# A change to a kernel

A Trainium2 kernel in raw Bass. Each change is traced through the code before it is run; then its result is given, and at the end why.

## The inputs

From the reference program:

~~~python
kernel_name = 'mk_macaron_d1_jaxref_r8_5af665'
~~~

The reference program's inputs, by name, type and shape:

~~~text
L0_attn_x: float32 [4, 512, 128]
L0_attn_Wq: float32 [128, 128]
L0_attn_bq: float32 [128]
L0_attn_Wk: float32 [128, 128]
L0_attn_bk: float32 [128]
L0_attn_Wv: float32 [128, 128]
L0_attn_bv: float32 [128]
L0_attn_Wp: float32 [128, 128]
L0_attn_bp: float32 [128]
L0_attn_Wo: float32 [128, 128]
L0_attn_bo: float32 [128]
L0_attn_u: float32 [1, 16, 1, 8]
L0_attn_v: float32 [1, 16, 1, 8]
L0_ffn_ln1_g: float32 [128]
L0_ffn_ln1_b: float32 [128]
L0_ffn_w1: float32 [512, 128]
L0_ffn_b1: float32 [512]
L0_ffn_ln2_g: float32 [512]
L0_ffn_ln2_b: float32 [512]
L0_ffn_w2: float32 [128, 512]
L0_ffn_b2: float32 [128]
~~~

## The kernel

This version passes the check below. Parts that the changes do not touch are left out, as marked.

~~~python
from contextlib import ExitStack
import numpy as np
import concourse.bass as bass
from concourse import mybir
F32 = mybir.dt.float32
F16 = mybir.dt.float16
U32 = mybir.dt.uint32
ALU = mybir.AluOpType
ACT = mybir.ActivationFunctionType
AX = mybir.AxisListType
B, S, D = 4, 512, 128
H, HP = 16, 8
HID = 512
NT = B * S // 128
HC = HID // 128
NI = 8
NQ = S // 4 // NI
NG = S // NI
KB = S // 32
EPS = 1e-5
SCALE = float(HP) ** -0.5
NP = NQ // 2
ZW = 2 * S - NI
ZB0 = S - NI + 2
STEPS = (27, 22)
TURN_STEPS = ({1: 1, 4: 2, 8: 3}, {0: 1, 3: 2, 6: 3})
XHAT1_STEPS = {12: 0, 16: 1, 19: 2, 22: 3}
TURN1_STEPS = {14: 0, 18: 1, 20: 2, 23: 3}
QK_STEPS = {17: 0, 20: 1, 22: 2, 24: 3}
QK_BANKS = ((0, 1), (0, 1), (4, 5), (0, 1))
VW = S + S // NI
V_GROUPS = 4 * B
V_EARLY = 6
LOADS_EVEN = 11
LOADS_ODD = 9
LOADS_POOL = 13
EARLY = 2 * HP
LOADS = 17
ZR = ZW - ZB0
def macaron_kernel(nc, ins, out):
    x_d, w12_d, vectors_d, rows_d, wqkv_d, wo_d, wp_emb_d, ident_d = ins
    qs_dram = nc.dram_tensor("qs_scratch", (D, 2, B, VW), F16, kind="Internal").ap()
    qc_dram = nc.dram_tensor("qc_scratch", (H, B, 2, HP, 2, S), F16, kind="Internal").ap()
    kc_dram = nc.dram_tensor("kc_scratch", (H, B, 2, HP, 2, S), F16, kind="Internal").ap()
    z_dram = nc.dram_tensor("z_scratch", (D, 2, 4, 2 * S), F16, kind="Internal").ap()
    at_dram = nc.dram_tensor("attn_scratch", (H, HP, 16, 128), F32, kind="Internal").ap()
    with ExitStack() as ctx:
        def sb(name, shape, dt=F32):
            return ctx.enter_context(nc.sbuf_tensor(name, shape, dt))
        def sem(name):
            return ctx.enter_context(nc.semaphore(name))
        x = sb("x", [128, NT, D])
        xT = sb("xT", [128, B * S])
        xh = sb("xh", [128, 4, D])
        ident = sb("ident", [128, 128])
        ones = sb("ones", [128, 128])
        w1T = sb("w1T", [128, HID], F16)
        w2c = sb("w2c", [128, HC, D + 1])
        mean16 = sb("mean16", [128, 1], F16)
        half_const = sb("half_const", [128, D])
        rows = sb("rows", [128, 2, D])
        wo_sb = sb("wo_sb", [128, D])
        vectors = sb("vectors", [128, 20])
        cols = sb("cols", [128, 32])
        minus_half = sb("minus_half", [128, 8])
        stat = sb("stat", [128, 4, 6])
        mv = sb("mv", [128, NT, 2])
        rs = sb("rs", [128, NT])
        gmean = sb("gmean", [128, NT])
        gvar = sb("gvar", [128, NT])
        grs = sb("grs", [128, NT])
        stage_q = sb("stage_q", [128, 2, B * NI, 2, NG], F16)
# ... lines 73 to 76 left out
        negmax = sb("negmax", [128, 8])
        rowsum = sb("rowsum", [128, H * NQ])
        pT = sb("pT", [128, 2, NQ, S])
        v_rep = sb("v_rep", [128, B * KB, D])
        v_diag = sb("v_diag", [128, 2, B * KB, 4, HP])
        sqsum = sb("sqsum", [128, 512])
        o_sb = sb("o_sb", [128, 2, 128])
        pairs = [ctx.enter_context(nc.psum_tensor(f"pair{i}", [128, 2, 512], F32)) for i in range(4)]
        ps = [pairs[i // 2][:, i % 2, :] for i in range(8)]
        pTf = pT[:, :, :, :].rearrange("p a q s -> p (a q s)")
        wq_sb, wk_sb, wv_sb, wp_sb = (pTf[:, 128 * n:128 * n + 128] for n in range(4))
        embT = pTf[:, 512:1024]
        wq_s = pTf[:, 2048:2176]
        w2g = pTf[:, 2176:2688].rearrange("p (c n) -> p c n", c=HC)
        w2b = pTf[:, 2688:3200].rearrange("p (c n) -> p c n", c=HC)
        pf = pTf[:, 3584:4096]
        half = pTf[:, 10240:14336].bitcast(F16).rearrange("p (a n) -> p a n", a=4)
        uh, ul, kh, kl = (half[:, n, :] for n in range(4))
        VQ = 2 * (14336 - 8192)
        vl = pTf[:, 8192:8192 + B * VW // 2].bitcast(F16).rearrange("p (b n) -> p b n", b=B)
        vh = pTf[:, 14336:14336 + B * VW // 2].bitcast(F16).rearrange("p (b n) -> p b n", b=B)
        k_full = pTf[:, 9344:9344 + S]
        zs = pTf[:, 10240:12288].bitcast(F16).rearrange("p (a n) -> p a n", a=4)
        w1_sb = pTf[:, 14336:14848].rearrange("p (c n) -> p c n", c=HC)
        w2_sb = pTf[:, 14848:15360]
        tern = pTf[:, 15360:16384].rearrange("p (a n) -> p a n", a=2)
        tmp_t = pTf[:, 4096:5120].rearrange("p (a n) -> p a n", a=2)
        vrf = v_rep[:, :, :].rearrange("p a n -> p (a n)")
        xT_high, xT_low = (vrf[:, n:n + 1024].bitcast(F16) for n in (0, 1024))
# ... lines 106 to 108 left out
        attnT = xT[:, :]
        rec = pTf[:, 2048:2304]
        rec_tokens = pTf[:, 2560:3584].rearrange("p (a n) -> p a n", a=2)
        recx = pTf[:, 4096:6144].rearrange("p (q h e) -> p q h e", q=NQ, h=H)
        g1c, lb1c, bqc, uc, vc, bkc, bpc = (vectors[:, n:n + 1] for n in range(7))
        g2c, lb2c, b1c = (vectors[:, n:n + HC] for n in (7, 11, 15))
# ... lines 115 to 121 left out
        minus_pivot = cols[:, 17:18]
        x_in = [sem(f"x_in{b}") for b in range(B)]
        w_in = sem("w_in")
        vectors_in = sem("vectors_in")
        rows_in = sem("rows_in")
        pos_weights_in = sem("pos_weights_in")
        ident_in = sem("ident_in")
        qkv_weights_in = sem("qkv_weights_in")
        wo_in = sem("wo_in")
        step_ready = sem("step_ready")
        half_step_ready = sem("half_step_ready")
        gelu_b1_ready = sem("gelu_b1_ready")
        pivot_summed = sem("pivot_summed")
        pivot_ready = sem("pivot_ready")
        wq_scaled = sem("wq_scaled")
        ones_set = sem("ones_set")
        wsum_ready = sem("wsum_ready")
        wtotal_ready = sem("wtotal_ready")
        dve_step = sem("dve_step")
# ... lines 141 to 163 left out
        v_mm = sem("v_mm")
# ... lines 165 to 170 left out
        v_copied = [sem("v_copied_even"), sem("v_copied_odd")]
# ... lines 172 to 186 left out
        probs_ready = sem("probs_ready")
        pT_ready = sem("pT_ready")
# ... lines 189 to 202 left out
        def x_made(eng, f, t):
            if f == 0:
                eng.wait_ge(x_in[t // 4], 16)
            elif f == 1:
                eng.wait_ge(ff[0]["x_new"], t + 1)
            else:
                eng.wait_ge(x_attn, t // 4 + 1)
        block = ctx.enter_context(nc.Block())
        def sums(m):
            g, c = divmod(m, HC)
            return (HC - 1) * g + max(c, 1)
        def moments(g):
            return pairs[1 + g % 2]
        def out_tile(t):
            return moments(t // 4)[:, t % 4 // 2, t % 2 * (D + 1):(t % 2 + 1) * (D + 1)]
        def v_bank(n):
            return 2 + n % 2 if n < V_EARLY else 2 + (n - V_EARLY) % 4
        def v_groups(step):
            early = [k + 1 for k in QK_STEPS if QK_STEPS[k] < B - 1]
            if step in early:
                return range(2 * early.index(step), 2 * early.index(step) + 2)
            return range(V_EARLY, V_GROUPS) if step - 1 in QK_STEPS else ()
        def score_pair(n):
            return pairs[(0, 1, 3)[n % 3]]
        def slot_before(h, n):
            return h * NP + (n - 2) if n >= 3 else h * NP + ((6, 7, 5)[n] + 1 - NP)
        def v_tiles(n):
            return v_rep[:, 4 * n:4 * n + 4, :].rearrange("p a n -> p (a n)")
        SQ0 = 2 * (D + 1) + 2
        def ln_bank(f, g):
            return 6 + g % 2
        def by_row(n, dst, src):
            if n == 0:
                return (dst.rearrange("p (j i g) -> p j i g", j=4, i=NI),
                        src.rearrange("p (j g i) -> p j i g", j=4, i=NI))
            return dst.rearrange("p (i g) -> p i g", i=NI), src.rearrange("p (g i) -> p i g", i=NI)
        def stage_content(eng, h, par, b, done):
            rows32 = qc_dram.rearrange("h b a p d n -> h b (a p d) n")[h][b]
            dst = stage_c[32 * b:32 * b + 32, par, :].rearrange("r (j b m) -> r j b m", j=4, b=B)[:, :, b]
            eng.dma_start(dst, rows32.rearrange("r (j m) -> r j m", j=4)).then_inc(done, 16)
        def stage_keys(eng, h, par, done):
            eng.dma_start(stage_k[:, par, :], kc_dram.rearrange("h b a p d n -> h (b a p d) n")[h]).then_inc(done, 16)
        def first_keys(eng, b, done):
            c = slice(b * S, (b + 1) * S)
            for a in range(2):
                r = 32 * b + 16 * a
                eng.dma_start(stage_k[r:r + 16, 0, :], rep_ap(half[0:HP, 2 + a, c], [(0, 2), (1, S)]))\
                    .then_inc(done, 16)
        def stage_queries(eng, h, par, done, rows_i=range(NI)):
            q_rows = qs_dram.rearrange("(h p) t b n -> h (p t) b n", p=HP)[h]
            for ii in rows_i:
                i = NI - 1 - ii
                dst = stage_q[16 * ii:16 * ii + 16, par, :, :, :].rearrange("r (b i) k g -> r b i (k g)", b=B)[:, :, i]
                eng.dma_start(dst, q_rows[:, :, i * NG:(i + 2) * NG]).then_inc(done, 16)
        def write_queries(eng, b, r, done):
            eng.dma_start(qs_dram[r, :, b, :], rep_ap(vl[r, b, :], [(VQ, 2), (1, VW)])).then_inc(done, 16)
        def write_content(eng, b, h0, h1, done):
            c = slice(b * S, (b + 1) * S)
            for a in range(2):
                eng.dma_start(qc_dram[h0:h1, b, a].rearrange("h p d n -> h (p d n)"), half[HP * h0:HP * h1, 0:2, c])\
                    .then_inc(done, 16)
        def write_keys(eng, b):
            c = slice(b * S, (b + 1) * S)
            for a in range(2):
                eng.dma_start(kc_dram[:, b, a].rearrange("h p d n -> h (p d n)"),
                              rep_ap(half[:, 2 + a, c], [(0, 2), (1, S)])).then_inc(k_out, 16)
        def rep_ap(view, dims):
            return bass.AP(view.tensor, view.offset, [list(view.ap[0])] + [list(d) for d in dims])
        @block.sync
        def _(sp):
            xv = x_d.rearrange("b (t p) d -> b p t d", p=128)
            for b in range(B):
                sp.dma_start(x[:, 4 * b:4 * b + 4, :], xv[b]).then_inc(x_in[b], 16)
            sp.dma_start(pTf[:, 384:1024], wp_emb_d).then_inc(pos_weights_in, 16)
            sp.dma_start(pTf[:, 0:384], wqkv_d).then_inc(qkv_weights_in, 16)
            sp.dma_start(wo_sb[:, :], wo_d).then_inc(wo_in, 16)
            sp.wait_ge(pos_split, 2)
            for t in range(2):
                sp.dma_start(z_dram[:, t, :, :], zs).then_inc(z_out, 16)
            def stage_pos(h, par):
                z_rows = z_dram.rearrange("(h p) t k n -> h (p t) k n", p=HP)[h]
                for low in range(2):
                    for kind, lo, at, n in ((low, 0, 0, S), (2 + low, ZB0, S, ZR)):
                        zr = z_rows[:, kind, :]
                        src = bass.AP(zr.tensor, zr.offset + lo, [[1, NI]] + [list(zr.ap[0])] + [[1, n]])
                        sp.dma_start(stage_z[:, par, low, at:at + n], src).then_inc(staged[par], 16)
# ... lines 289 to 322 left out
            def stage(h, par):
                stage_pos(h, par)
                for b in range(B):
                    stage_content(sp, h, par, b, staged[par])
                stage_keys(sp, h, par, staged[par])
                stage_queries(sp, h, par, staged[par])
            sp.wait_ge(scores_ready, NP)
            stage(2, 0)
            def send_o(h, par):
                sp.wait_ge(o_ready, h + 1)
                sp.dma_start(at_dram[h].rearrange("p j n -> j p n"),
                             o_sb[:, par, :]).then_inc(o_out[par], 16)
# ... lines 335 to 342 left out
            def read_o(h):
                sp.dma_start(attnT[HP * h:HP * h + HP, :], at_dram[h]).then_inc(attn_in, 16)
# ... lines 345 to 360 left out
        def _(pool):
# ... lines 362 to 369 left out
            nc.gpsimd.memset(v_diag[:, 0, :, :, :], 0.0).then_inc(v_diag_zero, 1)
            def ln_rstd(f, g, groups=1):
                s = ln[f]
                tiles = slice(4 * g, 4 * (g + groups))
                var, r = mv[:, tiles, 1], rs[:, tiles]
                pool.wait_ge(s["mean"], tiles.stop)
                m, a = (1.0, EPS) if f == 1 else (1 + EPS, EPS * EPS)
                nc.gpsimd.tensor_scalar(r, var, m, a, ALU.mult, ALU.add).then_inc(s["rstd0_"], groups)
                pool.wait_ge(s["rstd0_"], g + groups)
                nc.gpsimd.tensor_tensor(r, r, minus_half[:, 0:4 * groups], ALU.pow).then_inc(s["rstd"], groups)
            def ln_low(f, g):
                s = ln[f]
                c = slice(g * 512, (g + 1) * 512)
                pool.wait_ge(s["xT"], 2 * g + 2)
                nc.gpsimd.tensor_tensor(xT_low[:, c], xT[:, c], xT_high[:, c], ALU.subtract)\
                    .then_inc(s["xT_low"], 1)
            def ffn(f):
                s = ff[f]
                for n in range(STEPS[f]):
                    if n in TURN_STEPS[f] and (f == 0 or n):
                        ln_low(2 * f, TURN_STEPS[f][n])
                    if n in (1, 3) and f == 0:
                        ln_rstd(2 * f, (1, 3).index(n) + 2)
                    g = (n - 2) // 4
                    if n % 4 == 2 and g < B:
                        pool.wait_ge(ln[2 * f]["xhat"], 4 * g + 4)
                        if n == 2 and f == 0:
                            pool.wait_ge(const_ready, 1)
                        part = x[:, 4 * g:4 * g + 4, :]
                        nc.gpsimd.tensor_tensor(part, part, rep_ap(half_const[:, :], [(0, 4), (1, D)]), ALU.add)\
                            .then_inc(s["x_const"], 1)
                    g = (n - 8) // 4
                    if n % 4 == 0 and 0 <= g < B:
                        r, v = grs[:, 4 * g:4 * g + 4], gvar[:, 4 * g:4 * g + 4]
                        pool.wait_ge(s["gvar"], g + 1)
                        nc.gpsimd.tensor_scalar(r, v, 0.0, EPS, ALU.max, ALU.add).then_inc(s["gvar_eps"], 1)
                        pool.wait_ge(s["gvar_eps"], g + 1)
                        nc.gpsimd.tensor_tensor(r, r, minus_half[:, 0:4], ALU.pow).then_inc(s["grstd"], 1)
                    if f == 1:
                        continue
                    if n % 4 == 1 and 0 <= (n - 9) // 4 < B:
                        ln_rstd(1, (n - 9) // 4)
                    if n - 1 in QK_STEPS:
                        b = QK_STEPS[n - 1]
                        pool.wait_ge(q_split, 2 * b + 1)
                        nc.gpsimd.tensor_copy(vl[:, b, S:VW], vl[:, b, 1:NG + 1]).then_inc(v_extended, 1)
                        nc.gpsimd.tensor_copy(vh[:, b, S:VW], vh[:, b, 1:NG + 1]).then_inc(v_extended, 1)
                        if b < B - 1:
                            c = slice(b * S, (b + 1) * S)
                            pool.wait_ge(k_high, 2 * b + 2)
                            nc.gpsimd.tensor_tensor(kl[:, c], k_full, kh[:, c], ALU.subtract).then_inc(k_split, 1)
                        if b < B - 1:
                            pool.wait_ge(k_split, b + 1)
                            first_keys(pool, b, staged_pool)
                    if n in (22, 24, 26):
                        b = (22, 24, 26).index(n)
                        pool.wait_ge(u_out[b], 32)
                        stage_content(pool, 0, 0, b, staged_pool)
            ln_rstd(0, 0)
            ln_low(0, 0)
            ln_rstd(0, 1)
            ffn(0)
            pool.wait_ge(stage_zero, 6)
# ... lines 433 to 435 left out
            def spread_v(h, par):
                for quad in range(4):
                    q = slice(32 * quad, 32 * quad + 32)
                    pool.wait_ge(v_diag_ready, h * 4 + quad)
                    nc.gpsimd.tensor_copy(v_diag[q, par, :, quad, :],
                                          v_rep[q, :, bass.ds(h * HP, HP)]).then_inc(v_diag_ready, 1)
            nc.gpsimd.memset(v_diag[:, 1, :, :, :], 0.0).then_inc(v_diag_zero, 1)
            pool.wait_ge(v_diag_zero, 2)
            for par in range(2):
                pool.wait_ge(v_copied[par], V_GROUPS // 2)
            spread_v(0, 0)
            pool.wait_ge(q_out, 16 * B)
# ... lines 448 to 475 left out
        def _(act):
            act.dma_start(pTf[:, 14336:15360], w12_d).then_inc(w_in, 16)
            act.dma_start(ident[:, :], ident_d).then_inc(ident_in, 16)
            act.dma_start(vectors[:, :], vectors_d).then_inc(vectors_in, 16)
            act.dma_start(rows[:, :, :].rearrange("p a n -> p (a n)"),
                          bass.AP(rows_d.tensor, rows_d.offset, [[0, 128], [1, 2 * D]])).then_inc(rows_in, 16)
            def ln_evac(f, g):
                s = ln[f]
                act.wait_ge(s["turned"], 4 * g + 4)
                c = slice(g * 512, (g + 1) * 512)
                src = ps[ln_bank(f, g)]
                if f == 1:
                    nc.scalar.activation(xT[:, c], src, ACT.Copy).then_inc(s["xT"], 1)
                else:
                    nc.scalar.activation(xT_high[:, c], src, ACT.Identity, scale=g1c, bias=lb1c)\
                        .then_inc(s["xT"], 1)
                    nc.scalar.activation(xT[:, c], src, ACT.Identity, scale=g1c, bias=lb1c)\
                        .then_inc(s["xT"], 1)
            def q_high_halves(b):
                if b == 0:
                    act.wait_ge(bias_cols_ready, 2)
                    act.wait_ge(z_out, 16 * 2)
                act.wait_ge(q_mm, b + 1)
                for n, (hi, bias) in enumerate(((vh[:, b, 0:S], qvc), (uh[:, b * S:(b + 1) * S], quc))):
                    dst, src = by_row(1 - n, hi, ps[QK_BANKS[b][0]])
                    nc.scalar.activation(dst, src, ACT.Identity, bias=bias).then_inc(q_high, 1)
            def k_high_half(b):
                act.wait_ge(k_mm, b + 1)
                nc.scalar.activation(kh[:, b * S:(b + 1) * S], ps[QK_BANKS[b][1]], ACT.Identity, bias=bkc).then_inc(k_high, 1)
                if b < B - 1:
                    if b:
                        act.wait_ge(k_split, b)
                    nc.scalar.activation(k_full, ps[QK_BANKS[b][1]], ACT.Identity, bias=bkc).then_inc(k_high, 1)
            def ffn(f):
                s = ff[f]
                for n in range(STEPS[f]):
                    g, c = divmod(n, HC)
                    if n < NT:
                        act.wait_ge(s["hid"], n + 1)
                        if g >= 2:
                            act.wait_ge(s["ffn"], 4 * (g - 1))
                        nc.scalar.activation(ge[:, n % 8, :], ps[n % 2], ACT.Gelu, scale=wstep[:, 0:1],
                                             bias=b1c[:, c:c + 1]).then_inc(s["gelu"], 1)
                    if n in TURN_STEPS[f]:
                        ln_evac(2 * f, TURN_STEPS[f][n])
                    m = n - 1
                    if 0 <= m < NT:
                        act.wait_ge(s["gelu"], m + 1)
                        if m == 0 and f == 0:
                            act.wait_ge(pivot_ready, 1)
                        if m >= 3:
                            act.wait_ge(s["sq_summed"], sums(m - 3))
                        nc.scalar.activation(sq[:, m % 3, :], ge[:, m % 8, :], ACT.Square,
                                             bias=minus_pivot).then_inc(s["squared"], 1)
                    if f == 1:
                        continue
                    if n == 5:
                        act.wait_ge(pos_mm, 1)
                        nc.scalar.activation(pf, ps[5], ACT.Identity, bias=bpc).then_inc(pos_f, 1)
                    if n in TURN1_STEPS:
                        ln_evac(1, TURN1_STEPS[n])
                    if n - 1 in QK_STEPS:
                        q_high_halves(QK_STEPS[n - 1])
                        k_high_half(QK_STEPS[n - 1])
                    for m in v_groups(n - 1):
                        if m % 2 == 0:
                            act.wait_ge(v_mm, m + 1)
                            nc.scalar.activation(v_tiles(m), ps[v_bank(m)], ACT.Copy).then_inc(v_copied[0], 1)
            act.wait_ge(vectors_in, 16)
            nc.scalar.activation(gelu_b1, b1c, ACT.Gelu).then_inc(gelu_b1_ready, 1)
            ln_evac(0, 0)
            act.wait_ge(tern_turned, 1)
            nc.scalar.activation(w1T[:, :], ps[0], ACT.Copy).then_inc(w1_ready, 1)
            ffn(0)
            def exp_tile(h, q):
                if q % 2 == 0:
                    act.wait_ge(max_ready, h * NP + (q // 2 + 1))
                    if not (isinstance(h, int) and h * NQ + q < 6):
                        act.wait_ge(pT_ready, slot_before(h, q // 2))
                nc.scalar.activation(probs[:, q % 6, :], score_pair(q // 2)[:, q % 2, :], ACT.Exp,
                                     bias=negmax[:, q % 8:q % 8 + 1],
                                     accum_out=rowsum[:, bass.ds(h * NQ + q, 1)]).then_inc(probs_ready, 1)
            def take_o(h, par, pair):
                act.wait_ge(av_ready, h + 1)
                if not (isinstance(h, int) and h < 2):
                    act.wait_ge(o_out[par], pair * 16)
                nc.scalar.activation(o_sb[:, par, :], ps[4 + par][:, 0:128], ACT.Copy).then_inc(o_ready, 1)
            for h in range(2):
                for q in range(NQ):
                    exp_tile(h, q)
            for h in range(2, 4):
                for q in range(NQ):
                    exp_tile(h, q)
                    if q == 3:
                        take_o(h - 2, h % 2, 0)
            with act.Fori(0, (H - 4) // 2) as it:
                for k in range(2):
                    for q in range(NQ):
                        exp_tile(it * 2 + (4 + k), q)
                        if q == 3:
                            take_o(it * 2 + (2 + k), k, it + 1)
# ... lines 577 to 579 left out
            for b in (1, 3):
                for n in range(4):
                    act.wait_ge(rec_turned, n + 1)
                    nc.scalar.activation(
                        rec_tokens[:, b // 2, :].rearrange("p (j q i) -> p q j i", j=4, q=NQ)[:, 4 * n:4 * n + 4],
                        ps[n].rearrange("p (q j b i) -> p b q j i", q=4, j=4, b=B)[:, b],
                        ACT.Copy).then_inc(rec_out, 1)
            ln_evac(2, 0)
            ffn(1)
        @block.vector
        def _(dve):
            steps = [0]
            def chain(ins):
                ins.then_inc(dve_step, 1)
                steps[0] += 1
                dve.wait_ge(dve_step, steps[0])
            def ln_stats(f, g):
                s = ln[f]
                for t in range(4 * g, 4 * g + 4):
                    x_made(dve, f, t)
                    if t == 4 * g and (g or f):
                        dve.wait_ge(ln[f if g else f - 1]["mean"], 4 * g if g else NT)
                    nc.vector.bn_stats(stat[:, t % 4, :], x[:, t, :]).then_inc(s["stat"], 1)
                for t in range(4 * g, 4 * g + 4):
                    dve.wait_ge(s["stat"], t + 1)
                    nc.vector.bn_aggr(mv[:, t, :], stat[:, t % 4, :]).then_inc(s["mean"], 1)
            def ln_xhat(f, t):
                s = ln[f]
                dve.wait_ge(s["rstd"], t // 4 + 1)
                if t >= 4:
                    dve.wait_ge(s["turned"], t - 3)
                nc.vector.tensor_scalar(xh[:, t % 4, :], x[:, t, :], mv[:, t, 0:1], rs[:, t:t + 1],
                                        ALU.subtract, ALU.mult).then_inc(s["xhat"], 1)
            def ln_xhats(f, g):
                for t in range(4 * g, 4 * g + 4):
                    ln_xhat(f, t)
            def ternary(n, w):
                sc = wscale[:, n:n + 1]
                nc.vector.tensor_scalar(tmp_t[:, 0, :], w, sc, 0.5, ALU.mult, ALU.is_gt)
                chain(nc.vector.tensor_scalar(tmp_t[:, 1, :], w, sc, -0.5, ALU.mult, ALU.is_lt))
                nc.vector.tensor_tensor(tern[:, n, :], tmp_t[:, 0, :], tmp_t[:, 1, :], ALU.subtract)\
                    .then_inc(tern_ready, 1)
                dve.wait_ge(tern_ready, n + 1)
# ... lines 623 to 640 left out
            dve.wait_ge(step_ready, 1)
            nc.vector.tensor_scalar(half_step, wstep[:, 1:2], 0.5, None, ALU.mult).then_inc(half_step_ready, 1)
            ln_xhats(0, 1)
            dve.wait_ge(pivot_summed, 1)
            chain(nc.vector.tensor_reduce(pivot_sum, ps[5][:, 0:HC], AX.X, ALU.add, negate=True))
            nc.vector.tensor_scalar(minus_pivot, pivot_sum, 1.0 / HID, None, ALU.mult).then_inc(pivot_ready, 1)
            dve.wait_ge(vectors_in, 16)
            dve.wait_ge(tern_turned, 2)
# ... lines 649 to 654 left out
            def centre_w2():
                dve.wait_ge(w2g_ready, 1)
                dve.wait_ge(w2_summed, 1)
                nc.vector.scalar_tensor_tensor(w2c[:, :, 0:D], rep_ap(ps[4][:, 0:D], [(0, HC), (1, D)]),
                                               -1.0 / HID, w2g, ALU.mult, ALU.add).then_inc(w2_ready, 1)
                dve.wait_ge(rows_in, 16)
                dve.wait_ge(const_summed, 1)
                nc.vector.scalar_tensor_tensor(half_const[:, :], b2_row, 0.5, ps[2][:, 0:D],
                                               ALU.mult, ALU.add).then_inc(const_ready, 1)
            def split_positions():
                dve.wait_ge(pos_f, 1)
                dve.wait_ge(zs_zero, 1)
                chain(nc.vector.tensor_copy(zs[:, 0, 0:S], pf))
                nc.vector.tensor_copy(zs[:, 2, S + 1:2 * S], zs[:, 0, 0:S - 1]).then_inc(pos_split, 1)
                chain(nc.vector.tensor_tensor(zs[:, 1, 0:S], pf, zs[:, 0, 0:S], ALU.subtract))
                nc.vector.tensor_copy(zs[:, 3, S + 1:2 * S], zs[:, 1, 0:S - 1]).then_inc(pos_split, 1)
            def query_biases():
                for dst, src in ((quc, uc), (qvc, vc)):
                    chain(nc.vector.tensor_tensor(dst, bqc, src, ALU.add))
                    nc.vector.tensor_scalar(dst, dst, SCALE, None, ALU.mult).then_inc(bias_cols_ready, 1)
                dve.wait_ge(qkv_weights_in, 16)
                nc.vector.tensor_scalar(wq_s, wq_sb, SCALE, None, ALU.mult).then_inc(wq_scaled, 1)
            def add_attention(b):
                dve.wait_ge(wo_mm, b + 1)
                dve.wait_ge(x_bo, B)
                nc.vector.tensor_tensor(x[:, 4 * b:4 * b + 4, :], x[:, 4 * b:4 * b + 4, :],
                                        ps[4 + b % 2].rearrange("p (t n) -> p t n", t=4), ALU.add)\
                    .then_inc(x_attn, 1)
            def ffn(f):
                s = ff[f]
                for n in range(STEPS[f]):
                    g = (n - 8) // 4
                    if n % 4 == 0 and 0 <= g < B:
                        cols4 = slice(4 * g, 4 * g + 4)
                        dve.wait_ge(s["ffn"], 4 * g + 4)
                        dve.wait_ge(s["sq_mean"], g + 1)
                        mean = moments(g)[:, :, 0:2 * (D + 1)].rearrange("p a (t n) -> p a t n", t=2)[:, :, :, D]
                        nc.vector.tensor_scalar(gmean[:, cols4].rearrange("p (a t) -> p a t", a=2), mean,
                                                minus_pivot, None, ALU.add).then_inc(s["gmean"], 1)
                        dve.wait_ge(s["gmean"], g + 1)
                        nc.vector.tensor_tensor(gmean[:, cols4], gmean[:, cols4], gmean[:, cols4], ALU.mult)\
                            .then_inc(s["gmean_sq"], 1)
# ... lines 697 to 700 left out
                    g, c = divmod(m, HC)
                    if 0 <= m < NT and c:
                        dve.wait_ge(s["squared"], m + 1)
                        if m > 1:
                            dve.wait_ge(s["sq_summed"], sums(m) - 1)
                        if c == 1 and g:
                            dve.wait_ge(s["sq_split"], 2 * g)
                        nc.vector.tensor_tensor(sqsum[:, :], sq[:, (m - 1) % 3, :] if c == 1 else sqsum[:, :], sq[:, m % 3, :],
                                                ALU.add).then_inc(s["sq_summed"], 1)
                    if 0 <= m < NT and c == HC - 1:
                        dve.wait_ge(s["sq_summed"], sums(m))
                        if g:
                            dve.wait_ge(s["sq_mean"], g)
                        nc.vector.tensor_copy(sq_high, sqsum[:, :]).then_inc(s["sq_split"], 1)
                        dve.wait_ge(s["sq_split"], 2 * g + 1)
                        nc.vector.tensor_tensor(sq_low, sqsum[:, :], sq_high, ALU.subtract).then_inc(s["sq_split"], 1)
                    g = (n - 9) // 4
                    if n % 4 == 1 and 0 <= g < B:
                        dve.wait_ge(s["grstd"], g + 1)
                        dve.wait_ge(s["x_const"], g + 1)
                        for t in range(4 * g, 4 * g + 4):
                            nc.vector.scalar_tensor_tensor(x[:, t, :], out_tile(t)[:, 0:D], grs[:, t:t + 1],
                                                           x[:, t, :], ALU.mult, ALU.add).then_inc(s["x_new"], 1)
                    if f == 1:
                        continue
                    if n in (3, 5):
                        ln_xhats(0, (n + 1) // 2)
                    if n == 3:
                        ln_stats(0, 3)
                    if n == 6:
                        split_positions()
                    if n == 7:
                        query_biases()
                    if n % 4 == 1 and 0 <= (n - 9) // 4 < B:
                        ln_stats(1, (n - 9) // 4)
                    if n in XHAT1_STEPS:
                        ln_xhats(1, XHAT1_STEPS[n])
                    if n - 1 in QK_STEPS:
                        q_low_halves(QK_STEPS[n - 1])
                        if QK_STEPS[n - 1] == B - 1:
                            k_low_half(B - 1)
                    for m in v_groups(n - 1):
                        if m % 2:
                            dve.wait_ge(v_mm, m + 1)
                            nc.vector.tensor_copy(v_tiles(m), ps[v_bank(m)]).then_inc(v_copied[1], 1)
            def q_low_halves(b):
                c = slice(b * S, (b + 1) * S)
                dve.wait_ge(q_high, 2 * b + 2)
                for n, (hi, lo, bias) in enumerate(((vh[:, b, 0:S], vl[:, b, 0:S], qvc), (uh[:, c], ul[:, c], quc))):
                    dst, src = by_row(1 - n, lo, ps[QK_BANKS[b][0]])
                    high = by_row(1 - n, hi, ps[QK_BANKS[b][0]])[0]
                    for j in range(4 if n else 1):
                        part = (slice(None), j) if n else (slice(None),)
                        ins = nc.vector.scalar_tensor_tensor(dst[part], src[part], bias, high[part],
                                                             ALU.add, ALU.subtract)
                    ins.then_inc(q_split, 1)
            def k_low_half(b):
                c = slice(b * S, (b + 1) * S)
                dve.wait_ge(k_high, 2 * b + 1)
                nc.vector.scalar_tensor_tensor(kl[:, c], ps[QK_BANKS[b][1]], bkc, kh[:, c], ALU.add, ALU.subtract)\
                    .then_inc(k_split_last, 1)
# ... lines 762 to 766 left out
            def row_max(h, n):
                dve.wait_ge(scores_ready, h * NP + (n + 1))
                nc.vector.tensor_reduce(negmax[:, 2 * n % 8:2 * n % 8 + 2], score_pair(n)[:, :, :], AX.X,
                                        ALU.max, negate=True).then_inc(max_ready, 1)
            def turn(h, par, n):
                dve.wait_ge(probs_ready, h * NQ + (2 * n + 2))
                if n == 0 and isinstance(h, int) and h == 1:
                    for b in range(B):
                        dve.wait_ge(u_out[b], 32)
                    dve.wait_ge(k_out, 32 * B)
                    dve.wait_ge(q_out, 16 * B)
                if n == 0 and not (isinstance(h, int) and h < 2):
                    dve.wait_ge(av_ready, h - 1)
                nc.vector.transpose(pT[:, par, 2 * n:2 * n + 2, :].rearrange("p a s -> p (a s)"),
                                    probs[:, 2 * n % 6:2 * n % 6 + 2, :].rearrange("p a s -> p (a s)"))\
                    .then_inc(pT_ready, 1)
            def head(h, par, first=False):
                for n in range(NP):
                    row_max(h, n)
                    if n >= 1:
                        turn(h, par, n - 1)
                    elif not first:
                        turn(h - 1, 1 - par, NP - 1)
# ... lines 790 to 806 left out
            def scale_attention(b):
                for n in range(4):
                    dve.wait_ge(rec_turned, n + 1)
                    r = ps[n].rearrange("p (q j b i) -> p b q j i", q=4, j=4, b=B)[:, b]
                    a = av[:, b, 4 * n:4 * n + 4]
                    ins = nc.vector.tensor_tensor(a, a, r, ALU.mult)
                ins.then_inc(attn_scaled, 1)
# ... lines 814 to 824 left out
        def _(pe):
# ... lines 826 to 829 left out
            def turn_weights(n, bank):
                pe.wait_ge(tern_ready, n + 1)
                for c in range(HC):
                    ins = nc.tensor.transpose(bank[:, c * 128:(c + 1) * 128],
                                              tern[:, n, c * 128:(c + 1) * 128], ident[:, :])
                ins.then_inc(tern_turned, 1)
            def ln_turn(f, t):
                s = ln[f]
                g = t // 4
                pe.wait_ge(s["xhat"], t + 1)
                if g >= 2:
                    pe.wait_ge(s["xT"], (g - 1) * (1 if f == 1 else 2))
                elif f == 1:
                    pe.wait_ge(ln[0]["xT"], 2 * B)
                nc.tensor.transpose(ps[ln_bank(f, g)][:, (t % 4) * 128:(t % 4 + 1) * 128], xh[:, t % 4, :],
                                    ident[:, :]).then_inc(s["turned"], 1)
            def mean_squares(s, g):
                pe.wait_ge(s["sq_split"], 2 * g + 2)
                for t in range(4):
                    k = slice(t * 128, (t + 1) * 128)
                    o = moments(g)[:, 0, SQ0 + t:SQ0 + t + 1]
                    mm(o, sq_high[:, k], mean16[:, :], start=True, stop=False)
                    ins = mm(o, sq_low[:, k], mean16[:, :], start=False, stop=True)
                ins.then_inc(s["sq_mean"], 1)
            def ffn(f):
                s = ff[f]
                for n in range(STEPS[f]):
# ... lines 857 to 896 left out
                    if n == 3:
                        pe.wait_ge(pos_weights_in, 16)
                        pe.wait_ge(pivot_ready, 1)
                        mm(ps[5], wp_sb, embT, start=True, stop=True).then_inc(pos_mm, 1)
                    if n == 2:
                        for bank, src, ready, done in ((4, w2g, w2g_ready, w2_summed),
# ... lines 903 to 908 left out
                    if n in TURN1_STEPS:
                        for t in range(4):
                            ln_turn(1, 4 * TURN1_STEPS[n] + t)
                    if n in QK_STEPS:
                        q_product(QK_STEPS[n])
                        k_product(QK_STEPS[n])
                    for m in v_groups(n):
                        v_product(m)
            def q_product(b):
                pe.wait_ge(ln[1]["xT"], b + 1)
                if b == 0:
                    pe.wait_ge(wq_scaled, 1)
                    pe.wait_ge(qkv_weights_in, 16)
                    pe.wait_ge(ff[0]["gelu"], NT)
                elif b == 2:
                    pe.wait_ge(ff[0]["x_new"], NT)
                else:
                    pe.wait_ge(q_split, 2 * ((b + 1) // 2))
                mm(ps[QK_BANKS[b][0]], wq_s, xT[:, b * S:(b + 1) * S], start=True, stop=True).then_inc(q_mm, 1)
            def k_product(b):
                if b % 2:
                    pe.wait_ge(k_split, (b + 1) // 2)
                mm(ps[QK_BANKS[b][1]], wk_sb, xT[:, b * S:(b + 1) * S], start=True, stop=True).then_inc(k_mm, 1)
            def v_product(m):
                b, t = divmod(m, 4)
                if m == 0:
                    pe.wait_ge(ff[0]["x_new"], 3 * 4)
                elif m == V_EARLY:
                    pe.wait_ge(ff[0]["x_new"], NT)
                if m in (V_EARLY + 2, V_EARLY + 3):
                    pe.wait_ge(q_split, 2 * 3)
                    pe.wait_ge(k_split, 3)
                elif m >= V_EARLY + 4:
                    pe.wait_ge(v_copied[m % 2], m // 2 - 1)
                elif m >= 2:
                    pe.wait_ge(v_copied[m % 2], m // 2)
                for kq in range(4):
                    tokens = xT[:, b * S + 128 * t + 32 * kq:b * S + 128 * t + 32 * kq + 32]
                    for j in range(4):
                        ins = mm(ps[v_bank(m)][32 * j:32 * j + 32, kq * D:(kq + 1) * D], tokens, wv_sb,
                                 start=True, stop=True, skip_group_check=True)
                ins.then_inc(v_mm, 1)
            pe.wait_ge(ident_in, 16)
            for t in range(4):
                ln_turn(0, t)
            turn_weights(0, ps[0])
            pe.wait_ge(gelu_b1_ready, 1)
            mm(ps[5][:, 0:HC], ones[:, :], gelu_b1, start=True, stop=True).then_inc(pivot_summed, 1)
            pe.wait_ge(w1_ready, 1)
            ffn(0)
            pe.wait_ge(wo_in, 16)
            pe.wait_ge(vectors_in, 16)
            mm(ps[6][:, 0:D], rep_ap(bvc, [(0, D)]), wo_sb[:, :], start=True, stop=True).then_inc(bv_mm, 1)
            for par in range(2):
                pe.wait_ge(v_copied[par], V_GROUPS // 2)
            pe.wait_ge(bo_ready, 1)
            def scores(h, par, q):
                if not (isinstance(h, int) and h * NQ + q < 6):
                    pe.wait_ge(probs_ready, slot_before(h, q // 2) * 2 + (q % 2 - 1))
                bank = score_pair(q // 2)[:, q % 2, :]
                all_rows = stage_c[:, par, :].rearrange("k (m g) -> k m g", g=NQ)[:, :, q]
                for j in range(4):
                    mm(bank[32 * j:32 * j + 32, :], all_rows[:, 32 * j:32 * j + 32], stage_k[:, par, :],
                       start=True, stop=False, skip_group_check=True)
                for low in range(2):
                    for j in range(4):
                        a0 = 128 * j + NI * q
                        n = a0 + NI
                        m0 = S - NI - a0
                        mm(bank[32 * j:32 * j + 32, 0:n], stage_q[:, par, :, 0, j * NQ + q],
                           stage_z[:, par, low, m0:m0 + n], start=False, stop=False, skip_group_check=True)
                    for j in range(4):
                        a0 = 128 * j + NI * q
                        n = S - a0 - 2
                        ins = mm(bank[32 * j:32 * j + 32, a0 + 2:S], stage_q[:, par, :, 1, j * NQ + q],
                                 stage_z[:, par, low, S:S + n], start=False, stop=low == 1, skip_group_check=True)
                if q % 2:
                    ins.then_inc(scores_ready, 1)
            def values(h, par, kb, q0=0, q1=NQ):
                if kb == 0:
                    pe.wait_ge(pT_ready, h * NP + q1 // 2)
                    pe.wait_ge(v_diag_ready, (h + 1) * 4)
                    if not (isinstance(h, int) and h < 2):
                        pe.wait_ge(o_ready, h - 1)
                for b in range(B):
                    mov = pT[:, par, q0:q1, 32 * kb + NI * b:32 * kb + NI * (b + 1)]
                    ins = mm(ps[4 + par][32 * b:32 * b + 32, NI * q0:NI * q1],
                             v_diag[:, par, b * KB + kb, :, :].rearrange("p j e -> p (j e)"), mov,
                             start=(kb == 0), stop=(kb == KB - 1), skip_group_check=True)
                if kb == KB - 1 and q1 == NQ:
                    ins.then_inc(av_ready, 1)
            LAG = 6
            def head(h, par, staged_count, first=False):
                pe.wait_ge(staged[par], staged_count)
                for q in range(NQ):
                    scores(h, par, q)
                    if not first and q >= LAG:
                        values(h - 1, 1 - par, q - LAG)
                if not first:
                    for kb in range(NQ - LAG, KB):
                        values(h - 1, 1 - par, kb)
            pe.wait_ge(staged_pool, 16 * LOADS_POOL)
            head(0, 0, 16 * LOADS_EVEN, True)
            pe.wait_ge(staged_second, 16 * NI)
            head(1, 1, 16 * LOADS_ODD)
            head(2, 0, 16 * (LOADS + LOADS_EVEN))
            with pe.Fori(0, (H - 4) // 2) as it:
                for k in range(2):
                    head(it * 2 + (3 + k), 1 - k,
                         (it + (1 + k)) * (16 * LOADS) + 16 * (LOADS_EVEN if k else LOADS_ODD))
            head(H - 1, 1, 16 * ((H // 2 - 1) * LOADS + LOADS_ODD))
            for kb in range(KB):
                values(H - 1, 1, kb, 0, NQ // 2)
            for kb in range(KB):
                values(H - 1, 1, kb, NQ // 2, NQ)
            pe.wait_ge(recx_ready, 1)
            for n in range(4):
# ... lines 1026 to 1046 left out
def kernel(**inputs):
# ... lines 1048 to 1071 left out
    for name, value in laid_out:
        value = np.ascontiguousarray(value)
        arrays[f"in_{name}"] = value
        args.append(nc.dram_tensor(f"in_{name}", value.shape, mybir.dt.from_np(value.dtype),
                                   kind="ExternalInput").ap())
    out = nc.dram_tensor("out_0", (B, S, D), F32, kind="ExternalOutput").ap()
# ... lines 1078 to 1081 left out
~~~

## The check

Each version is built for the chip and then run in the instruction-level simulator with its race detector on. The run must end, and the outputs must be finite and agree with the reference within bounds. A version can fail by a data race, a semaphore race, a deadlock, NaN or inf, wrong values, a read of memory that it has not written, or a refusal by the build. The simulator fills memory that was never written with NaN and refuses most reads of bytes that still belong to an earlier tile.

## Change 1, to the kernel above

~~~diff
--- before.py
+++ after.py
@@ -25,12 +25,17 @@
 STEPS = (27, 22)
 TURN_STEPS = ({1: 1, 4: 2, 8: 3}, {0: 1, 3: 2, 6: 3})
 XHAT1_STEPS = {12: 0, 16: 1, 19: 2, 22: 3}
+MOMENT_STEPS = ({8: 0, 12: 1, 16: 2, 18: 3}, {8: 0, 12: 1, 16: 2, 20: 3})
+X_STEPS = ({9: 0, 13: 1, 17: 2, 19: 3}, {9: 0, 13: 1, 17: 2, 21: 3})
 TURN1_STEPS = {14: 0, 18: 1, 20: 2, 23: 3}
 QK_STEPS = {17: 0, 20: 1, 22: 2, 24: 3}
 QK_BANKS = ((0, 1), (0, 1), (4, 5), (0, 1))
 VW = S + S // NI
 V_GROUPS = 4 * B
-V_EARLY = 6
+V_STEPS = {20: (0, 2), 22: (2, 4), 24: (4, 12)}
+V_EARLY = 4
+V_HEAD = 12
+V_TILES = {8: 12, 10: 13, 12: 14, 14: 15}
 LOADS_EVEN = 11
 LOADS_ODD = 9
 LOADS_POOL = 13
@@ -216,12 +221,11 @@
         def out_tile(t):
             return moments(t // 4)[:, t % 4 // 2, t % 2 * (D + 1):(t % 2 + 1) * (D + 1)]
         def v_bank(n):
+            if n >= V_HEAD:
+                return 4 + n % 2
             return 2 + n % 2 if n < V_EARLY else 2 + (n - V_EARLY) % 4
         def v_groups(step):
-            early = [k + 1 for k in QK_STEPS if QK_STEPS[k] < B - 1]
-            if step in early:
-                return range(2 * early.index(step), 2 * early.index(step) + 2)
-            return range(V_EARLY, V_GROUPS) if step - 1 in QK_STEPS else ()
+            return range(*V_STEPS.get(step, (0, 0)))
         def score_pair(n):
             return pairs[(0, 1, 3)[n % 3]]
         def slot_before(h, n):
@@ -398,8 +402,8 @@
                         part = x[:, 4 * g:4 * g + 4, :]
                         nc.gpsimd.tensor_tensor(part, part, rep_ap(half_const[:, :], [(0, 4), (1, D)]), ALU.add)\
                             .then_inc(s["x_const"], 1)
-                    g = (n - 8) // 4
-                    if n % 4 == 0 and 0 <= g < B:
+                    g = MOMENT_STEPS[f].get(n)
+                    if g is not None:
                         r, v = grs[:, 4 * g:4 * g + 4], gvar[:, 4 * g:4 * g + 4]
                         pool.wait_ge(s["gvar"], g + 1)
                         nc.gpsimd.tensor_scalar(r, v, 0.0, EPS, ALU.max, ALU.add).then_inc(s["gvar_eps"], 1)
@@ -407,8 +411,8 @@
                         nc.gpsimd.tensor_tensor(r, r, minus_half[:, 0:4], ALU.pow).then_inc(s["grstd"], 1)
                     if f == 1:
                         continue
-                    if n % 4 == 1 and 0 <= (n - 9) // 4 < B:
-                        ln_rstd(1, (n - 9) // 4)
+                    if n in X_STEPS[f]:
+                        ln_rstd(1, X_STEPS[f][n])
                     if n - 1 in QK_STEPS:
                         b = QK_STEPS[n - 1]
                         pool.wait_ge(q_split, 2 * b + 1)
@@ -506,6 +510,9 @@
                     if b:
                         act.wait_ge(k_split, b)
                     nc.scalar.activation(k_full, ps[QK_BANKS[b][1]], ACT.Identity, bias=bkc).then_inc(k_high, 1)
+            def copy_values(m):
+                act.wait_ge(v_mm, m + 1)
+                nc.scalar.activation(v_tiles(m), ps[v_bank(m)], ACT.Copy).then_inc(v_copied[m % 2], 1)
             def ffn(f):
                 s = ff[f]
                 for n in range(STEPS[f]):
@@ -532,15 +539,14 @@
                     if n == 5:
                         act.wait_ge(pos_mm, 1)
                         nc.scalar.activation(pf, ps[5], ACT.Identity, bias=bpc).then_inc(pos_f, 1)
-                    if n in TURN1_STEPS:
-                        ln_evac(1, TURN1_STEPS[n])
                     if n - 1 in QK_STEPS:
                         q_high_halves(QK_STEPS[n - 1])
                         k_high_half(QK_STEPS[n - 1])
                     for m in v_groups(n - 1):
-                        if m % 2 == 0:
-                            act.wait_ge(v_mm, m + 1)
-                            nc.scalar.activation(v_tiles(m), ps[v_bank(m)], ACT.Copy).then_inc(v_copied[0], 1)
+                        if m % 2 == 0 or m < V_EARLY:
+                            copy_values(m)
+                    if n in TURN1_STEPS:
+                        ln_evac(1, TURN1_STEPS[n])
             act.wait_ge(vectors_in, 16)
             nc.scalar.activation(gelu_b1, b1c, ACT.Gelu).then_inc(gelu_b1_ready, 1)
             ln_evac(0, 0)
@@ -560,9 +566,12 @@
                 if not (isinstance(h, int) and h < 2):
                     act.wait_ge(o_out[par], pair * 16)
                 nc.scalar.activation(o_sb[:, par, :], ps[4 + par][:, 0:128], ACT.Copy).then_inc(o_ready, 1)
-            for h in range(2):
-                for q in range(NQ):
-                    exp_tile(h, q)
+            for q in range(NQ):
+                exp_tile(0, q)
+                if q - 1 in V_TILES:
+                    copy_values(V_TILES[q - 1])
+            for q in range(NQ):
+                exp_tile(1, q)
             for h in range(2, 4):
                 for q in range(NQ):
                     exp_tile(h, q)
@@ -683,8 +692,8 @@
             def ffn(f):
                 s = ff[f]
                 for n in range(STEPS[f]):
-                    g = (n - 8) // 4
-                    if n % 4 == 0 and 0 <= g < B:
+                    g = MOMENT_STEPS[f].get(n)
+                    if g is not None:
                         cols4 = slice(4 * g, 4 * g + 4)
                         dve.wait_ge(s["ffn"], 4 * g + 4)
                         dve.wait_ge(s["sq_mean"], g + 1)
@@ -714,8 +723,8 @@
                         nc.vector.tensor_copy(sq_high, sqsum[:, :]).then_inc(s["sq_split"], 1)
                         dve.wait_ge(s["sq_split"], 2 * g + 1)
                         nc.vector.tensor_tensor(sq_low, sqsum[:, :], sq_high, ALU.subtract).then_inc(s["sq_split"], 1)
-                    g = (n - 9) // 4
-                    if n % 4 == 1 and 0 <= g < B:
+                    g = X_STEPS[f].get(n)
+                    if g is not None:
                         dve.wait_ge(s["grstd"], g + 1)
                         dve.wait_ge(s["x_const"], g + 1)
                         for t in range(4 * g, 4 * g + 4):
@@ -731,8 +740,8 @@
                         split_positions()
                     if n == 7:
                         query_biases()
-                    if n % 4 == 1 and 0 <= (n - 9) // 4 < B:
-                        ln_stats(1, (n - 9) // 4)
+                    if n in X_STEPS[f]:
+                        ln_stats(1, X_STEPS[f][n])
                     if n in XHAT1_STEPS:
                         ln_xhats(1, XHAT1_STEPS[n])
                     if n - 1 in QK_STEPS:
@@ -740,7 +749,7 @@
                         if QK_STEPS[n - 1] == B - 1:
                             k_low_half(B - 1)
                     for m in v_groups(n - 1):
-                        if m % 2:
+                        if m % 2 and m >= V_EARLY:
                             dve.wait_ge(v_mm, m + 1)
                             nc.vector.tensor_copy(v_tiles(m), ps[v_bank(m)]).then_inc(v_copied[1], 1)
             def q_low_halves(b):
@@ -938,7 +947,7 @@
                 if m in (V_EARLY + 2, V_EARLY + 3):
                     pe.wait_ge(q_split, 2 * 3)
                     pe.wait_ge(k_split, 3)
-                elif m >= V_EARLY + 4:
+                elif V_EARLY + 4 <= m < V_HEAD:
                     pe.wait_ge(v_copied[m % 2], m // 2 - 1)
                 elif m >= 2:
                     pe.wait_ge(v_copied[m % 2], m // 2)
@@ -960,7 +969,7 @@
             pe.wait_ge(vectors_in, 16)
             mm(ps[6][:, 0:D], rep_ap(bvc, [(0, D)]), wo_sb[:, :], start=True, stop=True).then_inc(bv_mm, 1)
             for par in range(2):
-                pe.wait_ge(v_copied[par], V_GROUPS // 2)
+                pe.wait_ge(v_copied[par], V_HEAD // 2)
             pe.wait_ge(bo_ready, 1)
             def scores(h, par, q):
                 if not (isinstance(h, int) and h * NQ + q < 6):
@@ -1002,6 +1011,8 @@
                 pe.wait_ge(staged[par], staged_count)
                 for q in range(NQ):
                     scores(h, par, q)
+                    if first and q in V_TILES:
+                        v_product(V_TILES[q])
                     if not first and q >= LAG:
                         values(h - 1, 1 - par, q - LAG)
                 if not first:
~~~

### Trace

1. The hunks in order.
 - Constants: `MOMENT_STEPS` and `X_STEPS` move FFN 0's group 3 from steps 20/21 to 18/19. `V_STEPS` places v groups 0-3 at steps 20 and 22 and 4-11 at step 24. `V_EARLY` is 4, `V_HEAD` is 12, and `V_TILES` maps q 8, 10, 12, 14 to m 12-15.
 - `v_bank`: m >= 12 goes to PSUM bank 4 or 5. `v_groups` reads the table.
 - Pool: the `gvar`/`grs` and `ln_rstd(1, ...)` steps follow the tables.
 - Act: `copy_values` is added and takes odd m < 4. `ln_evac(1, ...)` moves after the QK evacuations. Head 0's exp loop copies tiles 12-15.
 - Vector: the moment, x and stats steps follow the tables, and odd copies start at m 5.
 - PE: the `v_copied` wait branch is bounded by `V_HEAD`, the wait before the heads is 6 instead of 8, and `v_product` is called inside head 0.

2. FFN 0 steps. Group 3 needs `dve.wait_ge(s["ffn"], 16)` and `s["sq_mean"]` 4 at step 18. The PE lines that produce them are partly left out (ffn). The vector's own `m` expression is left out too, so its exact trip cannot be fixed. Once `gmean` is made, pool at step 18 waits `gvar` 4 and the vector at 19 waits `grstd` 4 and `x_const` 4. `x_const` 4 comes from pool's step 14 ((14-2)//4 = 3). Nothing printed disagrees.

3. Does moving `ln_evac` create a cycle? At act step 18, `q_high_halves(0)` needs `q_mm` 1 from PE step 17, and `ln_evac(1,1)` needs `turned` 8 from PE step 18. PE step 20 turns group 2 and waits `xT` 1, made at act step 14, and `q_product(1)` waits `xT` 2, made at act step 18. At act step 23, QK for b=2 was issued at PE 22, then group 3 is evacuated. PE 24 waits `xT` 4. Every wait points to an earlier step, so no cycle appears.

4. Bank reuse up to m=11.
 - m=0 waits `x_new` 12, which frees pair 1 (group 2's moments).
 - m=2 and 3 wait `v_copied` 1 of their parity.
 - m=4 waits `x_new` 16 and `v_copied[0]` 2, so bank 2's m=2 is copied. m=5 waits `v_copied[1]` 2.
 - m=6 and 7 use banks 4 and 5 and wait `q_split` 6 and `k_split` 3, which follow the b=2 evacuations.
 - m=8 waits 3 (m=4 copied), m=9 waits 3 (m=5), m=10 waits 4 (m=6), m=11 waits 4 (m=7).
 These waits cover the previous reader of each bank.

5. `v_copied[1]` now has two incrementers: act for m 1, 3, 13, 15 and vector for 5, 7, 9, 11. Can their increments swap under a wait? The vector's copy of m=5 waits `v_mm` 6, and PE's m=5 waited for `v_copied[1]` 2, which only act's m=1 and 3 can give. Act's m=13 follows PE's m=13, which waited for 6. The two sets are chained apart.

6. Banks 4 and 5 in head 0. `score_pair` yields pairs 0, 1, 3, while pair 2 holds banks 4 and 5. m=12 waits `v_copied[0]` 6, so m=10 is read out. m=14 waits 7, from act's copy of m=12. `values` does not run in head 0. `values(0, 0, 0)` starts in head 1 after `v_diag_ready` 4. That needs pool's `spread_v(0,0)`, which still waits `V_GROUPS // 2` = 8 on both parities, so all sixteen copies are done.

7. Progress in head 0. After `exp_tile(0, 9)` act waits `v_mm` 13. PE issues m=12 after scores 8 without needing a later act operation, so act gets it. PE m=14 at q=12 needs `v_copied[0]` 7, given right after `exp_tile(0, 9)`. There is no deadlock.

8. The moved reads: `v_product` reads `xT` and `wv_sb` much later than before. Tokens of m 12-15 are `xT[:, 1536:2048]`. That buffer becomes `attnT` only through `read_o`, after o exists, and o needs `v_diag_ready`. `xT` is safe.

9. Who owns the bytes of `wv_sb` in head 0? It is `pTf[:, 128 * n:128 * n + 128]` with n=2, i.e. `pTf[:, 256:384]`, loaded by `sp.dma_start(pTf[:, 0:384], wqkv_d)`. `pTf` is the flattened `pT`, with par 0 at columns 0-8191. `turn(0, 0, 0)` writes `pT[:, 0, 0:2, :]`, which is columns 0-1023 and covers the V weights completely.

10. What orders that transpose against `v_product(12)`? `turn(0,0,0)` follows `row_max(0,1)`, so it has `scores_ready` 2 (scores q=0..3 done), and it waits `probs_ready` 2. Neither says anything about PE at q=8. Its extra waits are for h == 1 or h >= 2. In the other direction, PE before q=8 waits `slot_before(0,4)*2 - 1` = 3 on `probs_ready`, and scores 9 comes after m=12. Act reaches `probs_ready` 3 with `exp_tile(0,2)`, which takes no `pT_ready` wait (q < 6). m=12's own wait is `v_copied[0]` 6, already met before the heads. So PE's read of columns 256-383 and the vector's write of them have no path between them in either direction. The Trainium skill's overview says engines run in parallel and synchronize only through semaphores.

11. m=13 at q=10: `probs_ready` 3*2-1 = 5 and `v_copied[1]` 6. Exp tile 4 still needs no `pT_ready`, so this read is unordered too. m=14 at q=12: `probs_ready` 4*2-1 = 7 means `exp_tile(0,6)` ran, which waited `pT_ready` 1, so `turn(0,0,0)` has finished. That read is ordered after the overwrite and takes transposed probabilities for weights; m=15 does the same. Batch 3's values for those tiles would be finite and wrong.

12. In the version before, PE issued all V matmuls, and waited `v_copied` 8 of each parity, before any score, so `scores_ready` carried the end of all V matmuls to the vector engine. Calling `v_product` for m=12 to 15 inside head 0, after the scores that `turn(0, 0, 0)` waits for, takes them out of that chain. The vector lines left out (790-806) are not touched, and the printed `turn` and `head` hold no `v_mm` wait.

13. Weighing: the unordered overlap on `pTf[:, 256:384]` between matmuls of m=12 and 13 and the first transpose is met first and exists on every schedule. The wrong V tiles 14 and 15 are certain but show only at the outputs. With the detector on, a data race is the forecast.

Verdict before the run: it fails with a data race (chance of passing: 3 in 100).

### Result

The version failed with a data race.

~~~text
RaceCondition: Single-core race (core 0)
READ(pT) without proper synchronization with prior op WRITE(pT) which is DVE instruction #204, but this READ is only synchronized with DVE instructions through #203.
Prior Instruction I-1893 : DVE StreamTranspose wait:S[probs_ready]>=2 out=[dt.float32@pT_set:[[16384, 128], [1, 1024]]] in=[dt.float32@probs_set:[[3072, 128], [1, 1024]]]  update:S[pT_ready]++1
Current Instruction I-3150 :  PE Matmult wait:S[v_copied_even]>=6 out=[dt.float32@pair2_set:[[1024, 32], [1, 128]]] in=[dt.float32@pT_set+256:[[16384, 128], [1, 128]], dt.float32@xT_set+1536:[[2048, 128], [1, 32]]] start_tensor_calc=True stop_tensor_calc=True tile_size=(128, 32) tile_position=(0, 0) 
~~~

## Trying a fix

Step 10 found it: I-3150 is the m=12 matmul reading `pT_set+256`, which is `wv_sb`; I-1893, vector #204, is `turn(0, 0, 0)`. The late V products need weights outside `pT`, which also mends steps 11's m=13 to 15.

~~~diff
--- before.py
+++ after.py
@@ -66,4 +66,5 @@
         rows = sb("rows", [128, 2, D])
         wo_sb = sb("wo_sb", [128, D])
+        wv_keep = sb("wv_keep", [128, D])
         vectors = sb("vectors", [128, 20])
         cols = sb("cols", [128, 32])
@@ -683,4 +684,5 @@
                     nc.vector.tensor_scalar(dst, dst, SCALE, None, ALU.mult).then_inc(bias_cols_ready, 1)
                 dve.wait_ge(qkv_weights_in, 16)
+                nc.vector.tensor_copy(wv_keep[:, :], wv_sb)
                 nc.vector.tensor_scalar(wq_s, wq_sb, SCALE, None, ALU.mult).then_inc(wq_scaled, 1)
             def add_attention(b):
@@ -955,5 +957,5 @@
                     tokens = xT[:, b * S + 128 * t + 32 * kq:b * S + 128 * t + 32 * kq + 32]
                     for j in range(4):
-                        ins = mm(ps[v_bank(m)][32 * j:32 * j + 32, kq * D:(kq + 1) * D], tokens, wv_sb,
+                        ins = mm(ps[v_bank(m)][32 * j:32 * j + 32, kq * D:(kq + 1) * D], tokens, wv_keep[:, :],
                                  start=True, stop=True, skip_group_check=True)
                 ins.then_inc(v_mm, 1)
~~~

The copy follows `qkv_weights_in` and precedes the vector operation that raises `wq_scaled`, on which `q_product(0)` waits before any V product. No later write touches `wv_keep`, so all sixteen groups read sound weights. It adds 512 bytes per partition; the printed tensors leave room, though some are left out. No semaphore count changes. The remaining risk is a second fault in the moved copies or the left-out lines. Chance of passing: 86 in 100.

The patched version passed the check.

The run confirms that the patched kernel passes, the moved V products included; the patched version was not run on a chip. The patch cures the fault: the copy reads the weights before any transpose, and every V product then reads `wv_keep`. It keeps the whole change and all its overlaps. It gives up 512 bytes per partition and adds one vector copy. No printed place needs another repair.

## Why change 1 failed

The deciding rule is in the code (overlapping bytes, no wait) and in the Trainium skill's architecture overview: unsynced concurrent access to the same memory is a real hazard. Before the change, all V products were issued before the first score, so `scores_ready`, raised on a later matmul, protected the weights. A chip would be harmed: by the waits, m=14 must follow the transpose and multiplies by probabilities (not run).

The trace in hindsight. The forecast was right. Steps 9 and 10 decided it.

Step 11 is false in "Exp tile 4 still needs no `pT_ready`, so this read is unordered too". `exp_tile(0, 4)` waits `max_ready` 3, from `row_max(0, 2)`, which follows `turn(0, 0, 0)` on the vector queue. So m=13 comes after the overwrite.

Step 13 repeats this in "matmuls of m=12 and 13", where only m=12 is unordered, and in "wrong V tiles 14 and 15", where tile 13 belongs too. The patched version has neither fault, because `wv_keep` is separate.

Step 3 overstates in "Every wait points to an earlier step": by its own account `ln_evac(1, 1)` at act step 18 waits for the turns of PE step 18, the same step. PE's step 18 turns do not wait for that evacuation, so the finding of no cycle stands.

Step 2 left group 3's producers on left-out PE lines. The pass of the patched version, with the same step tables, supports that closing.

To carry over. When matmuls are moved past a phase boundary and the wait there is lowered, check whether their operands are aliases in a buffer that the next phase overwrites, and follow each wait back to the last instruction it covers.
